# A change to a kernel

A Trainium2 kernel in raw Bass. Each change is traced through the code before it is run; then its result is given, and at the end why.

## The inputs

From the reference program:

~~~python
kernel_name = 'mk_xattn_ffn_d2_seqx_r8_37a8e2'
~~~

The reference program's inputs, by name, type and shape:

~~~text
x: float32 [16, 56, 256]
ctx_1024: float32 [16, 1500, 128]
L0_xattn_Wq: float32 [256, 256]
L0_xattn_bq: float32 [256]
L0_xattn_Wk: float32 [128, 256]
L0_xattn_bk: float32 [256]
L0_xattn_Wv: float32 [128, 256]
L0_xattn_bv: float32 [256]
L0_xattn_Wkv_dca: float32 [128, 512]
L0_xattn_bkv_dca: float32 [512]
L0_xattn_qn_w: float32 [16]
L0_xattn_qn_b: float32 [16]
L0_xattn_kn_w: float32 [16]
L0_xattn_kn_b: float32 [16]
L0_xattn_kn_dca_w: float32 [16]
L0_xattn_kn_dca_b: float32 [16]
L0_xattn_Wo: float32 [256, 256]
L0_xattn_bo: float32 [256]
L0_ffn_input_ids: int32 [4, 128]
L0_ffn_gate_w: float32 [16, 256]
L0_ffn_gate_b: float32 [16]
L0_ffn_W1: float32 [16, 176, 256]
L0_ffn_W3: float32 [16, 176, 256]
L0_ffn_W2: float32 [16, 256, 176]
L0_ffn_Ws1: float32 [176, 256]
L0_ffn_Ws3: float32 [176, 256]
L0_ffn_Ws2: float32 [256, 176]
L1_xattn_Wq: float32 [256, 2048]
L1_xattn_Wk: float32 [128, 2048]
L1_xattn_Wv: float32 [128, 2048]
L1_xattn_Wo: float32 [2048, 256]
L1_xattn_gq: float32 [128]
L1_xattn_gk: float32 [128]
L1_ffn_w_gate: float32 [832, 256]
L1_ffn_w_up: float32 [832, 256]
L1_ffn_w_down: float32 [256, 832]
~~~

## The kernel

This version passes the check below. Parts that the changes do not touch are left out, as marked.

~~~python
from contextlib import ExitStack
import numpy as np
import concourse.bass as bass
from concourse import mybir
F32 = mybir.dt.float32
BF16 = mybir.dt.bfloat16
F32R = mybir.dt.float32r
U32 = mybir.dt.uint32
ALU = mybir.AluOpType
ACT = mybir.ActivationFunctionType
X = mybir.AxisListType.X
P = 128
B, NQ, D = 16, 56, 256
C, H = 128, 16
HQ = H * NQ
HALF = HQ // 2
SEQ, DCA = 1500, 16
NK = 12
TT = 2 * NQ
NT = B // 2
T = B * NQ
HD0, HD1 = D // H, 128
E, CAP, FF = 16, 128, 176
FI = 832
FT = 7
LASTF = FI - 6 * P
# ... lines 27 to 33 left out
MAGIC = 12582912.0
class Shared:
    pass
def first_splits(nc, g, ctx):
    sb = lambda n, s, d=F32: ctx.enter_context(nc.sbuf_tensor(f"n_{n}", s, d))
    N = lambda n: g.sem(f"n_{n}")
# ... lines 40 to 81 left out
def phase_keys(nc, g):
    with ExitStack() as ctx:
        sb = lambda n, s, d=F32: ctx.enter_context(nc.sbuf_tensor(f"n_{n}", s, d))
        N = lambda n: g.sem(f"n_{n}")
# ... lines 86 to 92 left out
        rs, eps0 = sb("rs", [P, NK, H]), sb("eps0", [P, 1])
        v1 = [sb(f"v1{i}", [P, NK, H, HD0 + 1]) for i in range(2)]
        kT = [sb(f"kT{i}", [P, 2, SEQ0]) for i in range(2)]
        slot = [ctx.enter_context(nc.psum_tensor(f"n_slot{i}", [P, 1024], F32)) for i in range(3)]
# ... lines 97 to 104 left out
        y_stored, v_stored, k_stored = two("y_stored"), two("v_stored"), two("k_stored")
# ... lines 106 to 115 left out
        def run(engine, step):
# ... lines 117 to 122 left out
            step(B - 1, 1, B // 2 - 1)
# ... lines 124 to 129 stand in the diff
                sp.wait_ge(y_split, b + 1)
                sp.dma_start(g.yhdram[b], yh[i][:, :].bitcast(F32)).then_inc(y_stored[i], 16)
                sp.dma_start(g.yldram[b], yl[i][:, :].bitcast(F32)).then_inc(y_stored[i], 16)
                if not isinstance(b, int) or b < B - 2:
                    sp.dma_start(yT[i][:, :], g.a["ctxT"][b + 2]).then_inc(yT_in[i], 16)
                sp.wait_ge(v_copied, NK * b + NK)
                sp.dma_start(g.vdram[b], v1[i][:, :, :, :].rearrange("p j h d -> p (j h d)")).then_inc(v_stored[i], 16)
                sp.wait_ge(kT_copied, NK * b + NK)
                sp.dma_start(g.kTdram[b], kT[i][:, :, :]).then_inc(k_stored[i], 16)
# ... lines 139 to 189 left out
        def _(pe):
            pe.wait_ge(w_split, 2)
            def step(b, i, pair):
                if held(b):
                    pe.wait_ge(y_split, b + 1)
                def squared_heads(j, s):
                    n, unit = rows1(j), 2 * (NK * b + j) + s
                    high, low = yh[i][:, j * P:j * P + n], yl[i][:, j * P:j * P + n]
                    if later(unit - 2):
                        pe.wait_ge(slot_free, unit - 2)
                    for c in range(0, 1024, 512):
                        cols = slice(1024 * s + c, 1024 * s + c + 512)
                        dst = slot[(2 * j + s) % 3][0:n, c:c + 512]
# ... lines 203 to 206 left out
                for j in range(NK):
                    if held(b):
                        squared_heads(j, 0)
                        n, t = rows0(j), NK * b + j
                        high, low = yh[i][:, j * P:j * P + n], yl[i][:, j * P:j * P + n]
# ... lines 212 to 317 left out
def phase_layernorm(nc, g, name, weights=False):
    with ExitStack() as ctx:
# ... lines 320 to 326 stand in the diff
            @block.sync
            def _(sp):
                for c in range(2):
                    load_wq(sp, g, c)
# ... lines 331 to 369 stand in the diff
        sb = lambda n, s, d=F32: ctx.enter_context(nc.sbuf_tensor(f"q0_{n}", s, d))
        S = lambda n: g.sem(f"q0_{n}")
        dif, wqa = sb("dif", [P, P]), sb("wqa", [P, 2, D])
        eps = sb("eps", [P, 1])
        qa, qc, sq, rq, qw = [[sb(f"{n}{i}", [P, T]) for i in range(2)] for n in ("qa", "qc", "sq", "rq", "qw")]
        q4 = sb("q4", [P, 4, T], F32R)
        ps = [ctx.enter_context(nc.psum_tensor(f"q0_ps{i}", [P, 2, 512], F32)) for i in range(4)]
# ... lines 377 to 465 left out
def phase_dca(nc, g):
    NKD = B * DCA
    GB = 4
    with ExitStack() as ctx:
        sb = lambda n, s, d=F32: ctx.enter_context(nc.sbuf_tensor(f"d_{n}", s, d))
        S = lambda n: g.sem(f"d_{n}")
# ... lines 472 to 482 left out
        sc = [ctx.enter_context(nc.psum_tensor(f"d_sc{i}", [P, 1024], F32)) for i in range(2)]
        pt, pv = [ctx.enter_context(nc.psum_tensor(f"d_{n}", [P, 512], F32)) for n in ("pt", "pv")]
        po = [ctx.enter_context(nc.psum_tensor(f"d_po{i}", [P, 512], F32)) for i in range(2)]
# ... lines 486 to 646 left out
    sb = lambda n, s, d=F32: ctx.enter_context(nc.sbuf_tensor(f"q1_{n}", s, d))
# ... lines 648 to 654 left out
    w, high, low = g.wq[c % 2][:, :, :], g.wqh[c % 2][:, :, :], g.wql[c % 2][:, :, :]
# ... lines 656 to 659 left out
def phase_queries1(nc, g):
    UNITS = NC * NT
    TR, HL, BACK = 3, 4, NT + 4
    with ExitStack() as ctx:
        sb = lambda n, s, d=F32: ctx.enter_context(nc.sbuf_tensor(f"q1_{n}", s, d))
        S = lambda n: g.sem(f"q1_{n}")
# ... lines 666 to 676 left out
        po = [ctx.enter_context(nc.psum_tensor(f"q1_po{i}", [P, 512], F32)) for i in range(2)]
# ... lines 678 to 683 left out
        out_psum, copied, q0_high, q0_split = S("out_psum"), S("copied"), S("q0_high"), S("q0_split")
# ... lines 685 to 858 left out
    sb = lambda n, s, d=F32: ctx.enter_context(nc.sbuf_tensor(f"a1_{n}", s, d))
# ... lines 860 to 865 left out
    sb = lambda n, s: ctx.enter_context(nc.sbuf_tensor(f"p1_{n}", s, F32))
# ... lines 867 to 885 left out
    rows = lambda j: P if j < NK - 1 else KR1
# ... lines 887 to 896 left out
        sb = lambda n, s, d=F32: ctx.enter_context(nc.sbuf_tensor(f"a1_{n}", s, d))
# ... lines 898 to 903 left out
        rden, on, oT = sb("rden", [P, FT]), sb("on", [P, FT, C]), sb("oT", [P, HQ])
# ... lines 905 to 907 left out
        N = lambda n: g.sem(f"a1_{n}")
# ... lines 909 to 1149 left out
            def step(b, pair, i, front, nxt, back, end):
                last = isinstance(b, int) and b == B
                if nxt:
                    low_q(b + 1, 1 - i)
                for j in range(NK):
                    n = rows(j)
                    if back and not (last and j in DVE_LAST) and not (isinstance(b, int) and b == B - 1 and j in DVE_END):
                        if j == 0 or last and j == 1:
                            pool.wait_ge(mb_ready, 2 * b)
                        pool.tensor_tensor(S[1 - i][0:n, j, :], S[1 - i][0:n, j, :], (Q if last else mb)[0:n, :], ALU.subtract)\
                            .then_inc(shifted, 1)
# ... lines 1161 to 1227 left out
    sb = lambda n, s: ctx.enter_context(nc.sbuf_tensor(f"a0_{n}", s, F32))
# ... lines 1229 to 1234 left out
    g.c0_in, g.w_in, g.b_in = [g.sem(f"a0_{n}") for n in ("c_in", "w_in", "b_in")]
# ... lines 1236 to 1251 left out
def phase_attention0(nc, g):
    rows = lambda j: P if j < NK - 1 else KR0
# ... lines 1254 to 1258 left out
    with ExitStack() as ctx:
        sb = lambda n, s, d=F32: ctx.enter_context(nc.sbuf_tensor(f"a0_{n}", s, d))
        two = lambda n, s, d=F32: [sb(f"{n}{i}", s, d) for i in range(2)]
        N = lambda n: g.sem(f"a0_{n}")
# ... lines 1263 to 1272 left out
        c_in, sel_set, ob_zero = g.c0_in, N("sel_set"), N("ob_zero")
# ... lines 1274 to 1291 left out
            def step(p, i, pair):
                if held(p + 1) and held(p):
                    if later(p):
                        sp.wait_ge(p_used, NK * p)
                    load_values(sp, g, p + 1, 1 - i)
                if held(p + 2) and held(p + 1):
                    sp.wait_ge(k_low, 3 * (p + 1) + 3)
                    load_keys(sp, g, p + 2)
                if held(p + 3) and held(p + 1):
                    sp.wait_ge(ql_built, 2 * (p + 1) + 2)
                    sp.dma_start(qc[1 - i][:, :, :], g.qcdram[p + 3]).then_inc(qc_in[1 - i], 16)
# ... lines 1303 to 1310 left out
        def _(pe):
# ... lines 1312 to 1338 left out
            def scores(b, i, j):
# ... lines 1340 to 1344 left out
                for half in range(2):
# ... lines 1346 to 1349 left out
                    dst = sc[(2 * j + half) % 3][0:n, 0:HALF]
# ... lines 1351 to 1378 left out
            def step(p, i, pair):
                for s in range(0, NK, 2):
                    if held(p):
                        scores(p, i, s)
                    groups(p, i, BETWEEN.get(s, ()))
                    if held(p):
                        scores(p, i, s + 1)
                    if s == NK - 2 and held(p + 1):
                        max_rows(p + 1)
                    if s == NK - 2 and held(p - 1):
                        denominators(p - 1)
                    groups(p, i, BEHIND.get(s, ()))
                    for j in (s - PV, s - PV + 1):
                        if s >= PV and held(p):
                            products(p, i, pair, j)
                        if s < PV and held(p - 1):
                            products(p - 1, 1 - i, pair - 1 + i, j + NK)
                    groups(p, i, LAST.get(s, ()))
# ... lines 1397 to 1406 left out
            def step(p, i, pair):
                for s in range(NK):
                    if held(p):
                        n, t = rows(s), NK * p + s
                        for unit in range(2):
                            act.wait_ge(s_ready, 2 * t + unit + 1)
                            if unit == 0 and later(t - 3):
                                act.wait_ge(p_used, t - 3)
                            act.activation(pr[0:n, s % 4, unit, :], sc[(2 * s + unit) % 3][0:n, 0:HALF], ACT.Exp).then_inc(p_ready, 1)
                    if s < 3 and held(p + 1):
                        high(p + 1, 1 - i, s)
            run(act, step)
        @block.gpsimd
        def _(pool):
            def low(b, i, chunk):
# ... lines 1422 to 1443 left out
            def step(p, i, pair):
                if held(p - 2):
                    divide(p - 2)
                for s in range(NK):
                    if s < 3 and held(p + 1):
                        low(p + 1, 1 - i, s)
                    if s in (6, 7) and held(p + 2):
                        spread_high(p + 2, i, pair + 1, s % 2)
                    if s in (8, 9) and held(p + 1):
                        spread_low(p + 1, 1 - i, s % 2)
# ... lines 1454 to 1505 left out
def phase_project0(nc, g):
    with ExitStack() as ctx:
        sb = lambda n, s, d=F32: ctx.enter_context(nc.sbuf_tensor(f"p0_{n}", s, d))
        N = lambda n: g.sem(f"p0_{n}")
        wr, wo, bv, bo, od, bvs = g.wr, g.wo, g.bv, g.bo, g.od, sb("bvs", [P, 2])
        po = [ctx.enter_context(nc.psum_tensor(f"p0_po{i}", [P, 512], F32)) for i in range(4)]
# ... lines 1512 to 1515 left out
        def _(pe):
            pe.wait_ge(w_in, 32)
            for m in range(NT // 2):
                if m == 0:
                    pe.wait_ge(od_ready, 2)
                for i in range(2):
                    t = 2 * m + i
                    dst = po[m][0:TT, i * D:(i + 1) * D]
# ... lines 1524 to 1530 left out
        def _(dve):
# ... lines 1532 to 1539 left out
            for m in range(NT // 2):
                dve.wait_ge(o_psum, m + 1)
                xs = g.x[:, 2 * m:2 * m + 2, :]
                dve.tensor_tensor(xs, xs, po[m][0:TT, :].rearrange("p (a n) -> p a n", a=2), ALU.add).then_inc(added, 1)
def phase_project1(nc, g):
    with ExitStack() as ctx:
        sb = lambda n, s, d=F32: ctx.enter_context(nc.sbuf_tensor(f"p1_{n}", s, d))
        N = lambda n: g.sem(f"p1_{n}")
# ... lines 1548 to 1550 left out
        ps = [ctx.enter_context(nc.psum_tensor(f"p1_ps{i}", [P, 512], F32)) for i in range(8)]
# ... lines 1552 to 1584 left out
        def _(dve):
# ... lines 1586 to 1593 left out
            for m in range(NT // 2):
                dve.wait_ge(back, m + 1)
                xs = g.x[:, 2 * m:2 * m + 2, :]
                dve.tensor_tensor(xs, xs, ps[m][0:TT, :].rearrange("p (a n) -> p a n", a=2), ALU.add).then_inc(added, 1)
def phase_moe(nc, g):
    SLOTS = E * CAP
    NOE = 99.0
    with ExitStack() as ctx:
# ... lines 1602 to 1626 stand in the diff
        side = N("side_steps")
        xT_psum, xT_ready, gu_psum, e_tanh, gated, h_ready, hT_psum, hT_ready, y_psum, y_ready = [
            N(n) for n in ("xT_psum", "xT_ready", "gu_psum", "e_tanh", "gated", "h_ready", "hT_psum", "hT_ready",
# ... lines 1630 to 1636 stand in the diff
        def stages(step):
# ... lines 1638 to 1640 left out
            for n in range(E, E + 3):
                step(n, n // 2, n % 2)
        at_stage = lambda n, lag: not isinstance(n, int) or lag <= n < E + lag
        @block.sync
        def _(sp):
            def load_w(lo, hi, sem):
                sp.dma_start(w13[:, lo:hi, :, :, :], g.a["W13"][:, lo:hi]).then_inc(sem, 16)
# ... lines 1648 to 1656 stand in the diff
            for i in range(2):
                sp.dma_start(xe[i][:, :], xbuf[i * CAP:(i + 1) * CAP, :]).then_inc(x_in[i], 16)
            with sp.Fori(0, E // 2 - 1) as u:
# ... lines 1660 to 1689 stand in the diff
                                   start=(k == 0), stop=(k == 1), skip_group_check=True)
# ... lines 1691 to 1722 left out
            at = lambda t, e: t[:, e:e + 1] if isinstance(e, int) else t[:, bass.ds(e, 1)]
# ... lines 1724 to 1760 left out
            with pe.Fori(0, E // 2 - 2) as u:
                for i in range(2):
                    step(2 * u + 4 + i, u + 2, i)
            for _ in s:
# ... lines 1765 to 1770 stand in the diff
            act.activation(ln[:, :, :], up[:, :, :], ACT.Ln).then_inc(act_steps, 1)
            act.wait_ge(steps, 8)
            act.activation(sc[:, :, :], sc[:, :, :], ACT.Sqrt).then_inc(act_steps, 1)
# ... lines 1774 to 1781 left out
            def step(n, pair, i):
                if at_stage(n, 1):
                    e = n - 1
                    act.wait_ge(gu_psum, e + 1)
                    if from_(n, 3):
                        act.wait_ge(gated, e - 1)
                    act.activation(th[1 - i][:, :], bGU[1 - i][:, 0:FF], ACT.Tanh, scale=0.5).then_inc(e_tanh, 1)
                if at_stage(n, 2):
                    e = n - 2
                    act.wait_ge(hT_psum, e + 1)
                    if from_(n, 4):
                        act.wait_ge(y_psum, e - 1)
                    act.activation(heT[i][:, 0, :], bH[i][:, 0:P], ACT.Copy).then_inc(hT_ready, 1)
                    act.activation(heT[i][0:FB, 1, :], bH[i][0:FB, P:2 * P], ACT.Copy).then_inc(hT_ready, 1)
                if at_stage(n, 3):
                    e = n - 3
                    act.wait_ge(y_psum, e + 1)
# ... lines 1799 to 1807 stand in the diff
                for i in range(2):
# ... lines 1809 to 1812 left out
        def _(dve):
            at = [0]
            def step(ins):
                at[0] += 1
                ins.then_inc(steps, 1)
                dve.wait_ge(steps, at[0])
            def bt(col):
                return col.unsqueeze(2).broadcast_to([TT, NT, E])
            def be(row):
# ... lines 1822 to 1828 stand in the diff
            dve.wait_ge(act_steps, 1)
            step(dve.tensor_scalar(a3(up), a3(ex), 1.0, None, ALU.add))
            step(dve.tensor_scalar(a3(dd), a3(up), 1.0, 1e-30, ALU.subtract, ALU.max))
            dve.reciprocal(a3(sk), a3(dd)).then_inc(side, 1)
            dve.tensor_scalar(a3(tmp), a3(up), 1.0, None, ALU.is_equal).then_inc(side, 1)
# ... lines 1834 to 1864 left out
            step(dve.tensor_copy(a3(pos), ps[0][0:TT, 0:NT * E].rearrange("p (t e) -> p t e", e=E)))
            for k in range(2):
                dve.tensor_tensor(a3(tmp if k else up), a3(oh[k]), a3(pos), ALU.mult).then_inc(side, 1)
                dve.wait_ge(side, 9 + 2 * k)
                dve.tensor_reduce(ps_[:, k, :], a3(tmp if k else up), X, ALU.add).then_inc(side, 1)
# ... lines 1870 to 1886 stand in the diff
                for half in range(2):
                    t_ = ts[0:m, half * HALF:(half + 1) * HALF]
                    h_ = hs[0:m, part, half * HALF:(half + 1) * HALF]
# ... lines 1890 to 1893 left out
                    dve.tensor_tensor(h_, h_, ps[3 + half][0:m, 0:HALF], ALU.mult).then_inc(sh_steps, 1)
            for t in range(NT):
                dve.wait_ge(sh_out, t + 1)
                dve.scalar_tensor_tensor(out=g.x[:, t, :], in0=ps[5 + t % 2][0:TT, 0:D], scalar=0.5, in1=g.x[:, t, :],
# ... lines 1898 to 1903 stand in the diff
                    dve.tensor_copy(xeT[i][:, :], bT[i][:, 0:2 * P]).then_inc(xT_ready, 1)
                if at_stage(n, 1):
                    e = n - 1
                    dve.wait_ge(e_tanh, e + 1)
                    if from_(n, 3):
                        dve.wait_ge(hT_psum, e - 1)
                    dve.scalar_tensor_tensor(out=he[1 - i][:, :], in0=th[1 - i][:, :], scalar=1.0,
                                             in1=bGU[1 - i][:, 0:FF], op0=ALU.add, op1=ALU.mult).then_inc(gated, 1)
                    dve.wait_ge(gated, e + 1)
                    dve.tensor_tensor(he[1 - i][:, :], he[1 - i][:, :], bGU[1 - i][:, FF:2 * FF], ALU.mult)\
                       .then_inc(h_ready, 1)
            s = stages(step)
            next(s)
            with dve.Fori(0, E // 2 - 2) as u:
                for i in range(2):
                    step(2 * u + 4 + i, u + 2, i)
            for _ in s:
# ... lines 1921 to 1931 stand in the diff
    g.wf = [sb("wg", [P, 2, FI]), sb("wu", [P, 2, FI]), sb("wd", [P, FT, D])]
    g.wq = [sb("wgq", [P, 2, FI], BF16), sb("wuq", [P, 2, FI], BF16), sb("wdq", [P, FT, D], BF16)]
    g.wabs, g.wm, g.wsc = sb("wabs", [P, 3]), sb("wm", [P, 3]), sb("wsc", [P, 3])
    g.wb_in, g.wd_zero, g.wabs_sums = g.sem("b_w_in"), g.sem("b_wd_zero"), g.sem("b_wabs_sums")
    g.wsum_psum, g.w_steps = g.sem("b_wsum_psum"), g.sem("b_w_steps")
# ... lines 1937 to 1943 left out
def sum_ternary(dve, g):
    dve.wait_ge(g.wb_in, 64)
    for m in range(3):
        dve.tensor_reduce(g.wabs[:, m:m + 1], g.wf[m][:, :, :], mybir.AxisListType.XY, ALU.add,
                          apply_absolute_value=True).then_inc(g.wabs_sums, 1)
# ... lines 1949 to 1961 left out
def phase_bitlinear(nc, g):
    with ExitStack() as ctx:
        sb = lambda n, s, d=F32: ctx.enter_context(nc.sbuf_tensor(f"b_{n}", s, d))
        N = lambda n: g.sem(f"b_{n}")
        wq, wm, w_steps = g.wq, g.wm, g.w_steps
        ma, sx, sg, cc = sb("ma", [TT, NT]), sb("sx", [TT, NT]), sb("sg", [TT, NT]), sb("cc", [TT, NT])
# ... lines 1968 to 1987 stand in the diff
            for half in range(2):
                sp.wait_ge(added, 4 * half + 4)
                sp.dma_start(o[:, 4 * half:4 * half + 4, :], g.x[:, 4 * half:4 * half + 4, :]).then_inc(stored, 16)
# ... lines 1991 to 2002 stand in the diff
                for m in range(2):
                    for lo, hi in FC:
                        for k in range(2):
                            mm = pe.matmul(pgu[m][0:TT, lo:hi], xqT[:, k, bass.ds(t * TT, TT)], wq[m][:, k, lo:hi],
                                           start=(k == 0), stop=(k == 1))
# ... lines 2008 to 2013 stand in the diff
                pe.wait_ge(hT_ready, 3 * t)
                for f in range(FT):
                    n = P if f < FT - 1 else LASTF
                    lo = f * TT if f < 4 else 512 + (f - 4) * TT
                    mm = pe.transpose(pt[0:n, lo:lo + TT], hh[i][:, f * P:f * P + n], g.ident[0:TT, 0:TT])
                mm.then_inc(hT_psum, 1)
                pe.wait_ge(hT_ready, 3 * t + 3)
                pe.wait_ge(added, t)
                for f in range(FT):
# ... lines 2023 to 2052 stand in the diff
                transposed(t)
# ... lines 2054 to 2087 stand in the diff
                dve.wait_ge(tanh_ready, t + 1)
                if not isinstance(t, int) or t >= 2:
                    dve.wait_ge(hT_psum, t - 1)
                dve.scalar_tensor_tensor(out=h[:, :], in0=th[:, :], scalar=1.0, in1=pgu[0][0:TT, 0:FI],
                                         op0=ALU.add, op1=ALU.mult).then_inc(h_steps, 1)
# ... lines 2093 to 2095 left out
                dve.tensor_reduce(m[:, 0:1], h[:, :], X, ALU.max, apply_absolute_value=True).then_inc(h_steps, 1)
                dve.wait_ge(h_steps, HS * t + 3)
                dve.tensor_scalar(m[:, 1:2], m[:, 0:1], c, 1e-5, ALU.mult, ALU.max).then_inc(h_steps, 1)
                dve.wait_ge(h_steps, HS * t + 4)
# ... lines 2100 to 2118 stand in the diff
                for i in range(2):
                    quantised(2 * u + 1 + i, 1 - i)
# ... lines 2121 to 2124 left out
def phase_setup(nc, g):
    loaded = g.sem("loaded")
    with nc.Block() as block:
        @block.sync
        def _(sp):
            items = [(g.x, g.a["x"]), (g.ident, g.a["ident"]), (g.ones, g.a["ones"]),
# ... lines 2131 to 2137 stand in the diff
    with ExitStack() as ctx:
        sb = lambda n, s, d=F32: ctx.enter_context(nc.sbuf_tensor(n, s, d))
        g = Shared()
        g.a, g.out = a, out
        g.sem = nc.alloc_semaphore
        g.x = sb("x", [TT, NT, D])
        g.rk = sb("rk", [P, B, NK, H])
# ... lines 2145 to 2158 stand in the diff
                    nc.sbuf_tensor(f"{name}_xnT", [P, 2, T], F32) as g.xnT:
                phase_layernorm(nc, g, name, weights)
# ... lines 2161 to 2188 left out
def laid_out(i):
    rows = lambda w: w.reshape(2, P, -1).transpose(1, 0, 2)
# ... lines 2191 to 2234 left out
    a["gw"] = rows(i["L0_ffn_gate_w"].T)
    a["gb"] = np.broadcast_to(i["L0_ffn_gate_b"], (TT, E))
    a["eid"] = np.broadcast_to(np.arange(E, dtype=np.float32) - 99, (TT, E))
# ... lines 2238 to 2243 stand in the diff
def kernel(**inputs):
# ... lines 2245 to 2257 left out
~~~

## The check

Each version is built for the chip and then run in the instruction-level simulator with its race detector on. The run must end, and the outputs must be finite and agree with the reference within bounds. A version can fail by a data race, a semaphore race, a deadlock, NaN or inf, wrong values, a read of memory that it has not written, or a refusal by the build. The simulator fills memory that was never written with NaN and refuses most reads of bytes that still belong to an earlier tile.

## Change 1, to the kernel above

~~~diff
--- before.py
+++ after.py
@@ -124,6 +124,8 @@
             step(B, 0, B // 2)
         @block.sync
         def _(sp):
+            sp.dma_start(g.xbuf[0:E * CAP, :], g.a["empty"]).then_inc(g.empty_out, 16)
+            sp.dma_start(g.ypairs[0:2 * T, :], g.a["zeros"]).then_inc(g.empty_out, 16)
             def step(b, i, pair):
                 if not held(b):
                     return
@@ -320,7 +322,8 @@
         sb = lambda n, s, d=F32: ctx.enter_context(nc.sbuf_tensor(f"{name}_{n}", s, d))
         st, mv, rs = sb("st", [TT, NT, 6]), sb("mv", [TT, NT, 2]), sb("rs", [TT, NT])
         ps = [ctx.enter_context(nc.psum_tensor(f"{name}_ps{i}", [P, 512], F32)) for i in range(4)]
-        stats, std, xn_ready = g.sem(f"{name}_stats"), g.sem(f"{name}_std"), g.sem(f"{name}_xn_ready")
+        stats, xn_ready = g.sem(f"{name}_stats"), g.sem(f"{name}_xn_ready")
+        std = [g.sem(f"{name}_std{half}") for half in range(2)]
         tr, copied = g.sem(f"{name}_tr"), g.sem(f"{name}_copied")
         block = ctx.enter_context(nc.Block())
         if weights:
@@ -331,39 +334,44 @@
             @block.gpsimd
             def _(pool):
                 split_wq(pool, g, 0)
+        HT = NT // 2
+        tiles = lambda half: slice(HT * half, HT * half + HT)
         @block.vector
         def _(dve):
-            for t in range(NT):
-                dve.bn_stats(st[:, t, :], g.x[:, t, :]).then_inc(stats, 1)
-            dve.wait_ge(stats, NT)
-            for t in range(NT):
-                dve.bn_aggr(mv[:, t, :], st[:, t, :]).then_inc(stats, 1)
-            dve.wait_ge(stats, 2 * NT)
-            dve.tensor_scalar(rs[:, :], mv[:, :, 1], 1e-5, None, ALU.add).then_inc(std, 1)
-            dve.wait_ge(std, 2)
-            dve.reciprocal(rs[:, :], rs[:, :]).then_inc(std, 1)
-            dve.wait_ge(std, 3)
-            for t in range(NT):
-                dve.tensor_scalar(g.xn[:, t, :], g.x[:, t, :], mv[:, t, 0:1], rs[:, t:t + 1],
-                                  ALU.subtract, ALU.mult).then_inc(xn_ready, 1)
+            for half in range(2):
+                for t in range(HT * half, HT * half + HT):
+                    dve.bn_stats(st[:, t, :], g.x[:, t, :]).then_inc(stats, 1)
+                dve.wait_ge(stats, NT * half + HT)
+                for t in range(HT * half, HT * half + HT):
+                    dve.bn_aggr(mv[:, t, :], st[:, t, :]).then_inc(stats, 1)
+                dve.wait_ge(stats, NT * half + NT)
+                dve.tensor_scalar(rs[:, tiles(half)], mv[:, tiles(half), 1], 1e-5, None, ALU.add).then_inc(std[half], 1)
+            for half in range(2):
+                dve.wait_ge(std[half], 2)
+                dve.reciprocal(rs[:, tiles(half)], rs[:, tiles(half)]).then_inc(std[half], 1)
+                dve.wait_ge(std[half], 3)
+                for t in range(HT * half, HT * half + HT):
+                    dve.tensor_scalar(g.xn[:, t, :], g.x[:, t, :], mv[:, t, 0:1], rs[:, t:t + 1],
+                                      ALU.subtract, ALU.mult).then_inc(xn_ready, 1)
             for n in range(0, 4, 2):
                 dve.wait_ge(tr, n + 1)
-                dve.tensor_copy(g.xnT[:, n // 2, 0:HALF], ps[n][:, 0:HALF]).then_inc(copied, 1)
+                dve.tensor_copy(g.xnT[:, 0, n // 2 * HALF:(n // 2 + 1) * HALF], ps[n][:, 0:HALF]).then_inc(copied, 1)
         @block.scalar
         def _(act):
-            act.wait_ge(std, 1)
-            act.activation(rs[:, :], rs[:, :], ACT.Sqrt).then_inc(std, 1)
+            for half in range(2):
+                act.wait_ge(std[half], 1)
+                act.activation(rs[:, tiles(half)], rs[:, tiles(half)], ACT.Sqrt).then_inc(std[half], 1)
             for n in range(1, 4, 2):
                 act.wait_ge(tr, n + 1)
-                act.activation(g.xnT[:, n // 2, HALF:T], ps[n][:, 0:HALF], ACT.Copy).then_inc(copied, 1)
+                act.activation(g.xnT[:, 1, n // 2 * HALF:(n // 2 + 1) * HALF], ps[n][:, 0:HALF], ACT.Copy).then_inc(copied, 1)
         @block.tensor
         def _(pe):
             for n in range(4):
-                k, half = n // 2, n % 2
-                pe.wait_ge(xn_ready, 4 * half + 4)
-                for t in range(4):
+                k, half = n % 2, n // 2
+                pe.wait_ge(xn_ready, HT * (half + 1))
+                for t in range(HT):
                     mm = pe.transpose(ps[n][:, t * TT:(t + 1) * TT],
-                                      g.xn[:, 4 * half + t, k * P:(k + 1) * P], g.ident[0:TT, 0:TT])
+                                      g.xn[:, HT * half + t, k * P:(k + 1) * P], g.ident[0:TT, 0:TT])
                 mm.then_inc(tr, 1)
 def phase_queries0(nc, g):
     with ExitStack() as ctx:
@@ -1602,25 +1610,26 @@
         sb = lambda n, s, d=F32: ctx.enter_context(nc.sbuf_tensor(f"m_{n}", s, d))
         N = lambda n: g.sem(f"m_{n}")
         r3 = lambda n: sb(n, [TT, NT, E])
-        gw, gb, eid, trash, low = g.router
+        gw, gb, eid, trash, low, pair_id = g.router
         lg, ab, ex, up, ln, dd, sc, sk = [r3(n) for n in ("lg", "ab", "ex", "up", "ln", "dd", "sc", "sk")]
         oh, tmp, A, pos = [r3("oh0"), r3("oh1")], r3("tmp"), r3("A"), r3("pos")
         mcol, ei, w, den = sb("mcol", [TT, NT]), sb("ei", [TT, 2, NT]), sb("w", [TT, 2, NT]), sb("den", [TT, NT])
-        ps_, valid, base, sidx, gidx = [sb(n, [TT, 2, NT]) for n in ("pcol", "valid", "base", "sidx", "gidx")]
-        su, gu = sb("su", [TT, 2 * NT], U32), sb("gu", [TT, 2 * NT], U32)
-        zero = sb("zero", [P, 2048])
+        ps_, valid, base, sidx = [sb(n, [TT, 2, NT]) for n in ("pcol", "valid", "base", "sidx")]
+        su, slot_pair = sb("su", [TT, 2 * NT], U32), sb("slot_pair", [P, E], U32)
+        rows = sb("rows", [TT, 2, NT, D + 1])
         FB = FF - P
         w13 = sb("w13", [P, E + 1, 2, 2, FF])
         w2a, w2b = sb("w2a", [P, E + 1, D]), sb("w2b", [FB, E + 1, D])
-        xe, xeT, ye = [[sb(f"{n}{i}", [P, 2 * P]) for i in range(2)] for n in ("xe", "xeT", "ye")]
+        xe = [sb(f"xe{i}", [P, D + 1]) for i in range(2)]
+        xeT, ye = [[sb(f"{n}{i}", [P, 2 * P]) for i in range(2)] for n in ("xeT", "ye")]
         th, he = [[sb(f"{n}{i}", [P, FF]) for i in range(2)] for n in ("th", "he")]
         heT = [sb(f"heT{i}", [P, 2, P]) for i in range(2)]
         hs, ts = sb("hs", [P, 2, T]), sb("ts", [P, T])
-        yg = sb("yg", [TT, 2 * NT, D])
+        yg = sb("yg", [TT, 2, NT, D])
         ps = [ctx.enter_context(nc.psum_tensor(f"m_ps{i}", [P, 512], F32)) for i in range(8)]
         c_in, w_in, x_in = g.router_in, [N("w_in0"), N("w_in1")], [N("x_in0"), N("x_in1")]
         shared_in = N("shared_in")
-        zeroed, zero_out, scattered = N("zeroed"), N("zero_out"), N("scattered")
+        rows_ready, scattered, pair_ready = N("rows_ready"), N("scattered"), N("pair_ready")
         gathered = [N("gathered0"), N("gathered1")]
         lg_psum, act_steps, steps, count_psum = N("lg_psum"), N("act_steps"), N("router_steps"), N("count_psum")
         sh_psum, sh_tanh, sh_steps, sh_out, sh_added = N("sh_psum"), N("sh_tanh"), N("sh_steps"), N("sh_out"), N("sh_added")
@@ -1630,7 +1639,7 @@
                            "y_psum", "y_ready")]
         y_stored, summed = [N("y_stored0"), N("y_stored1")], N("summed")
         block = ctx.enter_context(nc.Block())
-        xbuf, ybuf = g.xbuf, g.ybuf
+        xbuf, ypairs = g.xbuf, g.ypairs
         bT, bGU, bH, bY = [(ps[k], ps[k + 1]) for k in (0, 2, 4, 6)]
         SPLIT = [(0, E // 2), (E // 2, E)]
         from_ = lambda e, least: not isinstance(e, int) or e >= least
@@ -1648,9 +1657,6 @@
                 sp.dma_start(w2a[:, lo:hi, :], g.a["W2a"][:, lo:hi]).then_inc(sem, 16)
                 sp.dma_start(w2b[:, lo:hi, :], g.a["W2b"][:, lo:hi]).then_inc(sem, 16)
             load_w(E, E + 1, shared_in)
-            sp.wait_ge(zeroed, 1)
-            for n in range(0, SLOTS, 1024):
-                sp.dma_start(xbuf[n:n + 1024, :].rearrange("(p a) d -> p (a d)", p=P), zero[:, :]).then_inc(zero_out, 16)
             for n in range(2):
                 load_w(*SPLIT[n], w_in[n])
             sp.wait_ge(scattered, 16 * 2 * NT)
@@ -1660,30 +1666,39 @@
                 for i in range(2):
                     e = 2 * u + i
                     sp.wait_ge(xT_psum, e + 1)
+                    sp.wait_ge(pair_ready, e + 1)
                     sp.dma_start(xe[i][:, :], xbuf[bass.ds((e + 2) * CAP, CAP), :]).then_inc(x_in[i], 16)
+            for i in range(2):
+                sp.wait_ge(y_stored[i], 16 * (E // 2))
+            by_tile = ypairs[0:2 * T, :].rearrange("(k t p) d -> p k t d", k=2, t=NT)
+            for n in range(2):
+                for k in range(2):
+                    sp.dma_start(yg[:, k, 4 * n:4 * n + 4, :], by_tile[:, k, 4 * n:4 * n + 4, :]).then_inc(gathered[n], 16)
         @block.gpsimd
         def _(pool):
-            pool.memset(zero[:, :], 0.0).then_inc(zeroed, 1)
-            pool.wait_ge(zero_out, 16 * (SLOTS // 1024))
-            pool.wait_ge(steps, 29)
+            pool.wait_ge(c_in, 16 * 6)
+            pool.tensor_copy(rows[:, :, :, D], pair_id[:, :, :]).then_inc(rows_ready, 1)
+            pool.tensor_tensor(rows[:, 1, :, 0:D], g.xn[:, :, :], g.ones[0:TT, 0:1].unsqueeze(1).broadcast_to([TT, NT, D]),
+                               ALU.mult).then_inc(rows_ready, 1)
+            pool.wait_ge(rows_ready, 3)
+            pool.wait_ge(g.empty_out, 32)
+            pool.wait_ge(steps, 28)
             for t in range(NT):
                 for k in range(2):
                     pool.indirect_dma_start(
                         out=xbuf, out_offset=bass.IndirectOffsetOnAxis(ap=su[:, k * NT + t:k * NT + t + 1], axis=0),
-                        in_=g.xn[:, t, :], in_offset=None).then_inc(scattered, 16)
+                        in_=rows[:, k, t, :], in_offset=None).then_inc(scattered, 16)
+            for e in range(E):
+                pool.wait_ge(pair_ready, e + 1)
+                pool.wait_ge(y_ready, e + 1)
+                pool.indirect_dma_start(
+                    out=ypairs, out_offset=bass.IndirectOffsetOnAxis(ap=slot_pair[:, e:e + 1], axis=0),
+                    in_=ye[e % 2][:, :], in_offset=None).then_inc(y_stored[e % 2], 16)
             for i in range(2):
                 pool.wait_ge(y_stored[i], 16 * (E // 2))
-            for t in range(NT):
-                for k in range(2):
-                    n = k * NT + t
-                    pool.indirect_dma_start(
-                        out=yg[:, n, :], out_offset=None, in_=ybuf,
-                        in_offset=bass.IndirectOffsetOnAxis(ap=gu[:, n:n + 1], axis=0)).then_inc(gathered[t // 4], 16)
-            for i in range(2):
-                pool.wait_ge(gathered[i], 16 * NT)
         @block.tensor
         def _(pe):
-            pe.wait_ge(c_in, 16 * 5)
+            pe.wait_ge(c_in, 16 * 6)
             for t in range(NT):
                 for k in range(2):
                     mm = pe.matmul(ps[0][0:TT, t * E:(t + 1) * E], g.xnT[:, k, t * TT:(t + 1) * TT], gw[:, k, :],
@@ -1765,6 +1780,7 @@
                 pass
         @block.scalar
         def _(act):
+            act.activation(rows[:, 0, :, 0:D], g.xn[:, :, :], ACT.Copy).then_inc(rows_ready, 1)
             act.wait_ge(steps, 2)
             act.activation(ex[:, :, :], ab[:, :, :], ACT.Exp, scale=-1.0).then_inc(act_steps, 1)
             act.wait_ge(steps, 3)
@@ -1799,9 +1815,6 @@
                     if from_(n, 5):
                         act.wait_ge(y_stored[1 - i], 16 * (pair - 2 + i))
                     act.activation(ye[1 - i][:, :], bY[1 - i][:, 0:D], ACT.Copy, scale=0.5).then_inc(y_ready, 1)
-                    act.wait_ge(y_ready, e + 1)
-                    act.dma_start(ybuf[e * CAP:(e + 1) * CAP, :] if isinstance(e, int) else ybuf[bass.ds(e * CAP, CAP), :],
-                                  ye[1 - i][:, :]).then_inc(y_stored[1 - i], 16)
             s = stages(step)
             next(s)
             with act.Fori(0, E // 2 - 2) as u:
@@ -1822,7 +1835,7 @@
                 return row.unsqueeze(1).broadcast_to([TT, NT, E])
             a3 = lambda t: t[:, :, :]
             dve.wait_ge(lg_psum, 1)
-            dve.wait_ge(c_in, 16 * 5)
+            dve.wait_ge(c_in, 16 * 6)
             step(dve.tensor_copy(lg[:, :, :], ps[0][0:TT, 0:NT * E].rearrange("p (t e) -> p t e", e=E)))
             step(dve.scalar_tensor_tensor(out=a3(ab), in0=a3(lg), scalar=-1.0, in1=a3(lg), op0=ALU.mult,
                                           op1=ALU.max))
@@ -1870,17 +1883,14 @@
             dve.wait_ge(side, 12)
             step(dve.tensor_scalar(a3(valid), a3(ps_), float(CAP), None, ALU.is_lt))
             step(dve.tensor_scalar(a3(base), a3(ei), NOE, float(CAP), ALU.add, ALU.mult))
-            step(dve.tensor_tensor(a3(gidx), a3(ps_), a3(valid), ALU.mult))
             step(dve.tensor_tensor(a3(sidx), a3(base), a3(ps_), ALU.add))
-            dve.tensor_tensor(a3(gidx), a3(gidx), a3(base), ALU.add).then_inc(side, 1)
             dve.tensor_tensor(a3(sidx), a3(sidx), a3(trash), ALU.subtract).then_inc(side, 1)
-            dve.wait_ge(side, 14)
+            dve.wait_ge(side, 13)
             step(dve.tensor_tensor(a3(sidx), a3(sidx), a3(valid), ALU.mult))
             step(dve.tensor_tensor(a3(sidx), a3(sidx), a3(trash), ALU.add))
-            dve.tensor_copy(gu[:, :], gidx[:, :, :].rearrange("p k t -> p (k t)")).then_inc(side, 1)
             step(dve.tensor_copy(su[:, :], sidx[:, :, :].rearrange("p k t -> p (k t)")))
             dve.tensor_tensor(a3(w), a3(w), a3(valid), ALU.mult).then_inc(side, 1)
-            dve.wait_ge(side, 16)
+            dve.wait_ge(side, 14)
             dve.tensor_tensor(a3(w), a3(w), den[:, :].unsqueeze(1).broadcast_to([TT, 2, NT]), ALU.mult).then_inc(side, 1)
             for part in range(2):
                 m = FB if part else P
@@ -1898,6 +1908,9 @@
                                          op0=ALU.mult, op1=ALU.add).then_inc(sh_added, 1)
             def step(n, pair, i):
                 if at_stage(n, 0):
+                    dve.wait_ge(x_in[i], 16 * pair + 16)
+                    dve.tensor_copy(slot_pair[:, n:n + 1] if isinstance(n, int) else slot_pair[:, bass.ds(n, 1)],
+                                    xe[i][:, D:D + 1]).then_inc(pair_ready, 1)
                     dve.wait_ge(xT_psum, n + 1)
                     if from_(n, 2):
                         dve.wait_ge(gu_psum, n - 1)
@@ -1921,11 +1934,10 @@
                 pass
             for t in range(NT):
                 for k in range(2):
-                    n = k * NT + t
-                    dve.wait_ge(gathered[t // 4], 16 * NT)
+                    dve.wait_ge(gathered[t // 4], 32)
                     if t or k:
                         dve.wait_ge(summed, 2 * t + k)
-                    dve.scalar_tensor_tensor(out=g.x[:, t, :], in0=yg[:, n, :], scalar=w[:, k, t:t + 1],
+                    dve.scalar_tensor_tensor(out=g.x[:, t, :], in0=yg[:, k, t, :], scalar=w[:, k, t:t + 1],
                                              in1=g.x[:, t, :], op0=ALU.mult, op1=ALU.add).then_inc(summed, 1)
 def ternary_weights(nc, g, ctx):
     sb = lambda n, s, d=F32: ctx.enter_context(nc.sbuf_tensor(f"b_{n}", s, d))
@@ -1968,20 +1980,21 @@
         xq = sb("xq", [TT, NT, D])
         xqT = sb("xqT", [P, 2, T], BF16)
         th = sb("th", [TT, FI])
-        hh, hm = [sb(f"hh{i}", [TT, FI]) for i in range(2)], [sb(f"hm{i}", [TT, 4]) for i in range(2)]
+        hh, hm = [sb(f"hh{i}", [TT, FI]) for i in range(2)], [sb(f"hm{i}", [TT, 5]) for i in range(2)]
         hT = sb("hT", [P, FT, TT], BF16)
         pgu = [ctx.enter_context(nc.psum_tensor(f"b_pgu{i}", [P, 1024], F32)) for i in range(2)]
         pt = ctx.enter_context(nc.psum_tensor("b_pt", [P, 1024], F32))
         pd = ctx.enter_context(nc.psum_tensor("b_pd", [P, 512], F32))
         pw = ctx.enter_context(nc.psum_tensor("b_pw", [P, 512], F32))
-        rounded = N("rounded")
-        x_steps, xT_psum, xT_ready = N("x_steps"), N("xT_psum"), N("xT_ready")
+        magic, magic_set, xT_act = sb("magic", [P, 1]), N("magic_set"), N("xT_act")
+        x_quant, x_steps, xT_psum, xT_ready = N("x_quant"), N("x_steps"), N("xT_psum"), N("xT_ready")
         gu_psum, tanh_ready, h_steps, hT_psum, hT_ready, d_psum, added, stored = [
             N(n) for n in ("gu_psum", "tanh_ready", "h_steps", "hT_psum", "hT_ready", "d_psum", "added", "stored")]
         block = ctx.enter_context(nc.Block())
         h_sc = N("h_scaled")
-        HS = 7
+        HS, HT = 6, NT // 2
         FC = [(0, 512), (512, FI)]
+        turned = [pt[:, 0:512], pt[:, 512:1024], pd[:, :], pw[:, :]]
         @block.sync
         def _(sp):
             o = g.out.rearrange("b q d -> (b q) d").rearrange("(t p) d -> p t d", p=TT)
@@ -1991,12 +2004,11 @@
             sp.wait_ge(stored, 32)
         @block.tensor
         def _(pe):
-            pe.wait_ge(x_steps, 13)
             for n in range(4):
-                k, half = n // 2, n % 2
-                bank = [pt[:, 0:512], pt[:, 512:1024], pd[:, :], pw[:, :]][n]
+                k, half = n % 2, n // 2
+                pe.wait_ge(x_quant, HT * half + HT)
                 for t in range(4):
-                    mm = pe.transpose(bank[:, t * TT:(t + 1) * TT], xq[:, 4 * half + t, k * P:(k + 1) * P],
+                    mm = pe.transpose(turned[n][:, t * TT:(t + 1) * TT], xq[:, 4 * half + t, k * P:(k + 1) * P],
                                       g.ident[0:TT, 0:TT])
                 mm.then_inc(xT_psum, 1)
             def gate_up(t):
@@ -2008,6 +2020,9 @@
                 mm.then_inc(gu_psum, 1)
             def tile(t, i, last):
                 if not last:
+                    if isinstance(t, int) and t == 0:
+                        pe.wait_ge(xT_ready, 2)
+                        pe.wait_ge(xT_act, 2)
                     pe.wait_ge(h_steps, HS * t + 2)
                     gate_up(t + 1)
                 pe.wait_ge(h_steps, HS * t + HS)
@@ -2023,30 +2038,36 @@
                     n = P if f < FT - 1 else LASTF
                     mm = pe.matmul(pd[0:TT, 0:D], hT[0:n, f, :], wq[2][0:n, f, :], start=(f == 0), stop=(f == FT - 1))
                 mm.then_inc(d_psum, 1)
-            pe.wait_ge(w_steps, 12)
-            pe.wait_ge(xT_ready, 4)
+            pe.wait_ge(w_steps, 11)
+            pe.wait_ge(xT_ready, 1)
+            pe.wait_ge(xT_act, 1)
             gate_up(0)
-            with pe.Fori(0, NT // 2 - 1) as u:
-                for i in range(2):
-                    tile(2 * u + i, i, False)
-            tile(NT - 2, 0, False)
+            for t in range(NT - 1):
+                tile(t, t % 2, False)
             tile(NT - 1, 1, True)
         @block.scalar
         def _(act):
             def tanh(t, first):
                 act.wait_ge(gu_psum, t + 1)
                 if first:
-                    act.wait_ge(x_steps, 15)
+                    act.wait_ge(x_steps, 10)
                 else:
                     act.wait_ge(h_steps, HS * (t - 1) + 1)
                 act.activation(th[:, :], pgu[0][0:TT, 0:FI], ACT.Tanh, scale=sg[:, bass.ds(t, 1)]).then_inc(tanh_ready, 1)
             def transposed(t):
                 act.wait_ge(d_psum, t)
                 act.wait_ge(hT_psum, t + 1)
-                act.activation(hT[:, 0:4, :].rearrange("p f n -> p (f n)"), pt[:, 0:4 * TT], ACT.Copy).then_inc(hT_ready, 1)
-                act.activation(hT[:, 4:6, :].rearrange("p f n -> p (f n)"), pt[:, 512:512 + 2 * TT], ACT.Copy)\
-                   .then_inc(hT_ready, 1)
-                act.activation(hT[0:LASTF, 6, :], pt[0:LASTF, 512 + 2 * TT:512 + 3 * TT], ACT.Copy).then_inc(hT_ready, 1)
+                act.activation(hT[:, 0:4, :].rearrange("p f n -> p (f n)"), pt[:, 0:4 * TT], ACT.Identity,
+                               bias=magic[:, 0:1]).then_inc(hT_ready, 1)
+                act.activation(hT[:, 4:6, :].rearrange("p f n -> p (f n)"), pt[:, 512:512 + 2 * TT], ACT.Identity,
+                               bias=magic[:, 0:1]).then_inc(hT_ready, 1)
+                act.activation(hT[0:LASTF, 6, :], pt[0:LASTF, 512 + 2 * TT:512 + 3 * TT], ACT.Identity,
+                               bias=magic[0:LASTF, 0:1]).then_inc(hT_ready, 1)
+            act.wait_ge(magic_set, 1)
+            for n in range(1, 4, 2):
+                act.wait_ge(xT_psum, n + 1)
+                act.activation(xqT[:, 1, n // 2 * HALF:(n // 2 + 1) * HALF], turned[n][:, 0:HALF], ACT.Identity,
+                               bias=magic[:, 0:1]).then_inc(xT_act, 1)
             tanh(0, True)
             with act.Fori(0, NT - 1) as t:
                 tanh(t + 1, False)
@@ -2054,34 +2075,33 @@
             transposed(NT - 1)
         @block.vector
         def _(dve):
-            dve.tensor_reduce(ma[:, :], g.xn[:, :, :], X, ALU.max, apply_absolute_value=True).then_inc(x_steps, 1)
-            dve.wait_ge(x_steps, 1)
-            dve.tensor_scalar(ma[:, :], ma[:, :], 1e-5, None, ALU.max).then_inc(x_steps, 1)
-            dve.wait_ge(x_steps, 2)
-            dve.reciprocal(sx[:, :], ma[:, :]).then_inc(x_steps, 1)
-            dve.wait_ge(x_steps, 3)
-            dve.tensor_scalar(sx[:, :], sx[:, :], 127.0, None, ALU.mult).then_inc(x_steps, 1)
-            dve.wait_ge(x_steps, 4)
-            for t in range(NT):
-                ins = dve.tensor_scalar(xq[:, t, :], g.xn[:, t, :], sx[:, t:t + 1], 127.0, ALU.mult, ALU.min)
-                ins.then_inc(x_steps, 1)
-            dve.wait_ge(x_steps, 12)
-            dve.tensor_scalar(xq[:, :, :], xq[:, :, :], -128.0, MAGIC, ALU.max, ALU.add).then_inc(rounded, 1)
-            dve.wait_ge(rounded, 1)
-            dve.tensor_scalar(xq[:, :, :], xq[:, :, :], MAGIC, None, ALU.subtract).then_inc(x_steps, 1)
-            for n in range(4):
-                k, half = n // 2, n % 2
-                bank = [pt[:, 0:512], pt[:, 512:1024], pd[:, :], pw[:, :]][n]
-                dve.wait_ge(xT_psum, n + 1)
-                dve.tensor_copy(xqT[:, k, half * HALF:(half + 1) * HALF], bank[:, 0:HALF]).then_inc(xT_ready, 1)
-            dve.wait_ge(x_steps, 13)
+            dve.memset(magic[:, :], -MAGIC).then_inc(magic_set, 1)
+            def quantise(half):
+                tiles = slice(HT * half, HT * half + HT)
+                at = 4 * half
+                dve.tensor_reduce(ma[:, tiles], g.xn[:, tiles, :], X, ALU.max, apply_absolute_value=True).then_inc(x_steps, 1)
+                dve.wait_ge(x_steps, at + 1)
+                dve.tensor_scalar(ma[:, tiles], ma[:, tiles], 1e-5, None, ALU.max).then_inc(x_steps, 1)
+                dve.wait_ge(x_steps, at + 2)
+                dve.reciprocal(sx[:, tiles], ma[:, tiles]).then_inc(x_steps, 1)
+                dve.wait_ge(x_steps, at + 3)
+                dve.tensor_scalar(sx[:, tiles], sx[:, tiles], 127.0, None, ALU.mult).then_inc(x_steps, 1)
+                dve.wait_ge(x_steps, at + 4)
+                for t in range(HT * half, HT * half + HT):
+                    dve.tensor_scalar(xq[:, t, :], g.xn[:, t, :], sx[:, t:t + 1], MAGIC, ALU.mult, ALU.add).then_inc(x_quant, 1)
+            for half in range(2):
+                quantise(half)
             dve.tensor_scalar(sg[:, :], ma[:, :], wm[0:TT, 0:1], 0.5 / 127.0, ALU.mult, ALU.mult).then_inc(x_steps, 1)
             dve.wait_ge(w_steps, 11)
-            dve.wait_ge(x_steps, 14)
+            dve.wait_ge(x_steps, 9)
             dve.tensor_tensor(cc[:, :], sg[:, :], ma[:, :], ALU.mult).then_inc(x_steps, 1)
-            dve.wait_ge(x_steps, 15)
+            dve.wait_ge(x_steps, 10)
             dve.tensor_scalar(cc[:, :], cc[:, :], wm[0:TT, 1:2], 1.0 / 127.0, ALU.mult, ALU.mult).then_inc(w_steps, 1)
             dve.wait_ge(w_steps, 12)
+            for n in range(0, 4, 2):
+                dve.wait_ge(xT_psum, n + 1)
+                dve.tensor_scalar(xqT[:, 0, n // 2 * HALF:(n // 2 + 1) * HALF], turned[n][:, 0:HALF], MAGIC, None, ALU.subtract)\
+                    .then_inc(xT_ready, 1)
             def quantised(t, i):
                 h, m = hh[i], hm[i]
                 c = cc[:, bass.ds(t, 1)]
@@ -2100,19 +2120,14 @@
                 dve.reciprocal(m[:, 2:3], m[:, 1:2]).then_inc(h_steps, 1)
                 dve.wait_ge(h_steps, HS * t + 5)
                 dve.tensor_scalar(m[:, 3:4], m[:, 2:3], c, 127.0, ALU.mult, ALU.mult).then_inc(h_sc, 1)
-                dve.wait_ge(h_sc, 3 * t + 1)
-                dve.tensor_scalar(h[:, :], h[:, :], m[:, 3:4], 127.0, ALU.mult, ALU.min).then_inc(h_sc, 1)
-                dve.wait_ge(h_sc, 3 * t + 2)
-                dve.tensor_scalar(h[:, :], h[:, :], -128.0, MAGIC, ALU.max, ALU.add).then_inc(h_sc, 1)
-                dve.wait_ge(h_sc, 3 * t + 3)
-                dve.tensor_scalar(h[:, :], h[:, :], MAGIC, None, ALU.subtract).then_inc(h_steps, 1)
-                dve.tensor_scalar(m[:, 2:3], m[:, 1:2], wm[0:TT, 2:3], 1.0 / 127.0, ALU.mult, ALU.mult)\
-                   .then_inc(h_steps, 1)
+                dve.tensor_scalar(m[:, 4:5], m[:, 1:2], wm[0:TT, 2:3], 1.0 / 127.0, ALU.mult, ALU.mult).then_inc(h_sc, 1)
+                dve.wait_ge(h_sc, 2 * t + 2)
+                dve.tensor_scalar(h[:, :], h[:, :], m[:, 3:4], MAGIC, ALU.mult, ALU.add).then_inc(h_steps, 1)
             def add(t, i):
                 dve.wait_ge(d_psum, t + 1)
                 dve.wait_ge(h_steps, HS * t + HS)
                 xs = g.x[:, t, :] if isinstance(t, int) else g.x[:, bass.ds(t, 1), :][:, 0]
-                dve.scalar_tensor_tensor(out=xs, in0=pd[0:TT, 0:D], scalar=hm[i][:, 2:3], in1=xs,
+                dve.scalar_tensor_tensor(out=xs, in0=pd[0:TT, 0:D], scalar=hm[i][:, 4:5], in1=xs,
                                          op0=ALU.mult, op1=ALU.add).then_inc(added, 1)
             quantised(0, 0)
             with dve.Fori(0, NT // 2 - 1) as u:
@@ -2131,7 +2146,7 @@
                      (g.cen, g.a["cen"]), (g.blk, g.a["blk"]), (g.hmask, g.a["hmask"]), (g.bkdrow, g.a["bkd"])]
             for dst, src in items:
                 sp.dma_start(dst[tuple(slice(None) for _ in dst.shape)], src).then_inc(loaded, 16)
-            for dst, src in zip(g.router, ("gw", "gb", "eid", "trash", "low")):
+            for dst, src in zip(g.router, ("gw", "gb", "eid", "trash", "low", "pair")):
                 sp.dma_start(dst[tuple(slice(None) for _ in dst.shape)], g.a[src]).then_inc(g.router_in, 16)
             sp.wait_ge(loaded, 16 * len(items))
 def build(nc, a, out):
@@ -2145,14 +2160,15 @@
         g.ident, g.ones = sb("ident", [P, P]), sb("ones", [P, P])
         g.cen, g.blk, g.hmask = sb("cen", [P, P]), sb("blk", [P, P]), sb("hmask", [P, 8])
         g.bkdrow = sb("bkdrow", [1, D])
-        g.router = [sb("gw", [P, 2, E]), sb("gb", [TT, E]), sb("eid", [TT, E]), sb("trash", [TT, 2, NT]), sb("low", [TT, TT])]
+        g.router = [sb("gw", [P, 2, E]), sb("gb", [TT, E]), sb("eid", [TT, E]), sb("trash", [TT, 2, NT]), sb("low", [TT, TT]), sb("pair", [TT, 2, NT])]
         g.router_in = g.sem("router_in")
         g.qdram, g.odram = [nc.dram_tensor(f"{n}dram", [B, P, HQ], F32).ap() for n in ("q", "o")]
         g.qcdram = nc.dram_tensor("qcdram", [B, P, 4, NQ], F32).ap()
         g.kTdram = nc.dram_tensor("kTdram", [B, P, 2, SEQ0], F32).ap()
         g.vdram = nc.dram_tensor("vdram", [B, P, NK * H * (HD0 + 1)], F32).ap()
-        g.xbuf = nc.dram_tensor("xbuf", [E * CAP + 2 * T, D], F32).ap()
-        g.ybuf = nc.dram_tensor("ybuf", [E * CAP, D], F32).ap()
+        g.xbuf = nc.dram_tensor("xbuf", [E * CAP + 2 * T, D + 1], F32).ap()
+        g.ypairs = nc.dram_tensor("ypairs", [2 * T + E * CAP, D], F32).ap()
+        g.empty_out = g.sem("empty_out")
         g.yhdram, g.yldram = [nc.dram_tensor(f"{n}dram", [B, P, SEQ], F32).ap() for n in ("yh", "yl")]
         def with_normed(name, *phases, weights=False):
             with nc.sbuf_tensor(f"{name}_xn", [TT, NT, D], F32) as g.xn, \
@@ -2238,6 +2254,10 @@
     token = np.arange(NT)[None, None, :] * TT + np.arange(TT)[:, None, None]
     a["WgT"], a["WuT"] = rows(i["L1_ffn_w_gate"].T), rows(i["L1_ffn_w_up"].T)
     a["WdT"] = i["L1_ffn_w_down"].T
+    a["pair"] = (np.arange(2)[None, :, None] * T + token).astype(np.float32)
+    a["empty"] = np.zeros((E * CAP, D + 1), np.float32)
+    a["empty"][:, D] = 2 * T + np.arange(E * CAP)
+    a["zeros"] = np.zeros((2 * T, D), np.float32)
     a["trash"] = (E * CAP + 2 * token + np.arange(2)[None, :, None]).astype(np.float32)
     return a
 _OUTS = [((B, NQ, D), "float32")]
~~~

### Trace

1. Hunks in order.
- `phase_keys` sync: two DRAM-to-DRAM fills, `xbuf` from `empty` and `ypairs` rows 0 to 2T from `zeros`, on `g.empty_out`.
- `phase_layernorm`: the work is split in halves, `std` becomes two semaphores, and the order of k and half in `ps[n]` and `xnT` is swapped.
- `phase_moe` allocation: `zero`, `gidx`, `gu` leave; `rows`, `slot_pair`, `pair_id` come; `xe` has 257 columns and `yg` a new shape.
- moe sync, Pool, ACT: zero fill removed, rows carry a pair number, the result is scattered by Pool into `ypairs`, the gather is a plain DMA.
- moe DVE: one `step` and two `side` increments fewer, `pair_ready` added.
- `phase_bitlinear`: quantise by halves, MAGIC removed after the transpose, `HS` 7 to 6, `hm` 5 wide, PE loop unrolled.
- Setup, build and `laid_out`: `pair`, `empty`, `zeros`, `ypairs`, `empty_out`.

2. Fills. `xbuf[0:2048, :]` is [2048, 257] and `empty` is `(E * CAP, D + 1)`; `ypairs[0:1792]` is [1792, 256] and so is `zeros`. `g.empty_out` is created in `build` with the buffers. Could a scatter overtake a fill? Pool has `pool.wait_ge(g.empty_out, 32)`, the full sum of both, before its first scatter. Both DMAs share the semaphore, but only the total is waited for, so no partial count can mislead.

3. Layernorm counts. HT is 4, NT 8. Half 0: four bn_stats reach 4, wait 4, four bn_aggr reach 8, wait `NT * 0 + NT` = 8. Half 1: 12 and 16, waits 12 and 16. `std[half]`: DVE 1, ACT waits 1 and makes 2, reciprocal waits 2 and makes 3, DVE waits 3. Each half has its own chain, so half 1's add cannot satisfy half 0's wait for the Sqrt. That is what the split semaphore is for.

4. Layernorm transposes. n = 0: k 0, half 0; n = 1: k 1, half 0; n = 2: k 0, half 1; n = 3: k 1, half 1. PE waits xn_ready 4, 4, 8, 8. DVE takes n = 0, 2 into `xnT[:, 0, ...]` at 0:448 and 448:896; ACT takes n = 1, 3 into `xnT[:, 1, ...]`. All four quarters are written, from four different banks.

5. Moe rows. `rows[:, :, :, D]` takes `pair_id` after c_in 96, six router DMAs. Pool fills k = 1 from `g.xn` times ones, broadcast to [112, 8, 256], all in SBUF; ACT fills k = 0. Three increments, and Pool waits `rows_ready, 3`, the total, so both engines' writes are complete before the DMA reads.

6. Router counts. The `gidx` step leaves, so the `su` copy moves from 29 to 28, and Pool waits 28. `side`: 12 before, sidx subtract 13, wait 13; w times valid 14, wait 14; last product 15. Does a later printed line want 16 or 17? None does; lines 1890 to 1893 are left out, in the shared-expert loop. The final sum reads `w` long after, behind waits on later DVE work.

7. Expert stream. DVE at n waits `x_in[i]` at 16*pair+16: n = 0: 16 on x_in[0]; n = 4: pair 2, 48, the third load; n = 15: pair 7, 128. It copies column 256 to `slot_pair` column n, float to U32, at most 1792 + 2047 = 3839, exact and inside ypairs' 3840 rows. Sync reloads `xe[i]` with e + 2 after xT_psum e+1 and pair_ready e+1, so both readers are done. Last u = 6 loads expert 15. PE's use of `xe` is in left-out lines.

8. Result scatter. Pool for e waits pair_ready and y_ready e+1, then stores `ye[e % 2]` on `y_stored[e % 2]`. ACT at n = 5 (pair 2, i 1) is about to write ye[0] for e = 2 and waits y_stored[0] at 16*(2-2+1) = 16: the store of e = 0. At n = 6 it writes ye[1] for e = 3 and waits y_stored[1] at 16. At n = 18: pair 9, i 0, e = 15, wait 112, the seventh store on ye[1]. Only one store is in flight per semaphore. Is there a cycle? Pool needs DVE and ACT; ACT needs only older stores; no DVE line in the expert steps waits for Pool.

9. Are indices unique? Taken slots hold k*T + token, empty ones 2T + slot, so no two rows of a scatter collide; the Trainium skill's page on DMA requires this of an indirect scatter. Dropped pairs keep the zero rows, and `w` has been multiplied by valid.

10. Gather. Sync waits 128 on both y_stored, then reads `(k t p)` with 2*8*112 = 1792 rows, matching the pair number k*T + t*112 + p. Two DMAs per `gathered[n]`; DVE waits 32. Zero fills precede through Pool's wait.

11. Space in moe. `rows` is 16448 bytes per partition, `zero` gave back 8192. Visible tensors of the phase come to roughly 144 KB, the visible shared ones about 40 KB. Other allocations are left out, so no exact total; nothing printed shows an overflow. The semaphore total cannot be formed either; the growth is a handful.

12. Bitlinear quantise. at = 0: x_steps 1 to 4; at = 4: 5 to 8. `x_quant` 4 then 8; PE waits 4, 4, 8, 8. sg is 9, cc 10, waits 9 and 10; tanh's first wait is 10. |x*sx| stays at 127 up to rounding error, so dropping the clips changes no rounded integer. Fp32 transposes carry MAGIC + integer; the PSUM page says transposes write the input dtype uncast. The subtraction then gives exact small integers for bf16.

13. MAGIC bias. `magic` is set by DVE; ACT waits `magic_set, 1` before its first Identity, and `[0:LASTF, 0:1]` is 64 partitions like its output. By the ScalarE page scale and bias are one fma, so the result is exact, and Identity is cheap filler in the sets.

14. Banks and PE. DVE empties turned[0] and turned[2], ACT [1] and [3]. `gate_up(0)` reads columns 0:112, which need n = 0 and 1: waits 1 and 1. Tile 0 waits 2 and 2 before writing pt and pd. PE waits w_steps 11 rather than 12; the twelfth is `cc`, which only DVE reads, and `quantised` starts after DVE's own wait for 12.

15. h_steps per tile: two products, reduce 3, max 4, reciprocal 5, rounded h 6 = HS. h_sc: m3 is 2t+1, m4 2t+2, wait 2t+2 before h. `add` reads m[:, 4:5], written by then and inside the five columns. Step t = 3: waits 20 for the next gate_up, 24 for h. PE tiles 0 to 6 use t % 2, tile 7 uses 1. hT_ready still rises by 3 a tile.

16. Weighing. No step left a fault. The riskiest new access is the scatter of `ye` by `slot_pair` against the reload of `xe`, closed by `sp.wait_ge(pair_ready, e + 1)` and Pool's own wait on `pair_ready`. Residual doubt lies in space and semaphore totals and the left-out PE lines. The forecast is a pass.

Verdict before the run: it passes the check (chance of passing: 83 in 100).

### Result

The version passed the check. It also gave the right result on a Trainium2 chip.

## Why change 1 passed

A near version failed with a semaphore race:

~~~text
SemaphoreRace: PE (I-18574) waits for semaphore $186 b_xT_ready >= 2, which can be met by Activation (I-18794) (incremented it to 1), DVE (I-18867) (incremented it to 2) and also by DVE (I-18867) (incremented it to 2), DVE (I-18869) (incremented it to 3): on hardware the wait may pass after either.
~~~

From that version to this one (the hunks that bear on the fault; 3 others are left out):

~~~diff
--- before.py
+++ after.py
@@ -1987,5 +1987,5 @@
         pd = ctx.enter_context(nc.psum_tensor("b_pd", [P, 512], F32))
         pw = ctx.enter_context(nc.psum_tensor("b_pw", [P, 512], F32))
-        magic, magic_set = sb("magic", [P, 1]), N("magic_set")
+        magic, magic_set, xT_act = sb("magic", [P, 1]), N("magic_set"), N("xT_act")
         x_quant, x_steps, xT_psum, xT_ready = N("x_quant"), N("x_steps"), N("xT_psum"), N("xT_ready")
         gu_psum, tanh_ready, h_steps, hT_psum, hT_ready, d_psum, added, stored = [
@@ -2022,5 +2022,6 @@
                 if not last:
                     if isinstance(t, int) and t == 0:
-                        pe.wait_ge(xT_ready, 4)
+                        pe.wait_ge(xT_ready, 2)
+                        pe.wait_ge(xT_act, 2)
                     pe.wait_ge(h_steps, HS * t + 2)
                     gate_up(t + 1)
@@ -2039,5 +2040,6 @@
                 mm.then_inc(d_psum, 1)
             pe.wait_ge(w_steps, 11)
-            pe.wait_ge(xT_ready, 2)
+            pe.wait_ge(xT_ready, 1)
+            pe.wait_ge(xT_act, 1)
             gate_up(0)
             for t in range(NT - 1):
@@ -2066,5 +2068,5 @@
                 act.wait_ge(xT_psum, n + 1)
                 act.activation(xqT[:, 1, n // 2 * HALF:(n // 2 + 1) * HALF], turned[n][:, 0:HALF], ACT.Identity,
-                               bias=magic[:, 0:1]).then_inc(xT_ready, 1)
+                               bias=magic[:, 0:1]).then_inc(xT_act, 1)
             tanh(0, True)
             with act.Fori(0, NT - 1) as t:
~~~

The easiest place to break is the split copy of the transposed `xq`. DVE fills `xqT[:, 0, ...]` from n = 0 and 2, Activation fills `xqT[:, 1, ...]` from n = 1 and 3, and nothing orders the copies of one engine against those of the other. `gate_up(0)` reads columns 0:112 of both k, so it needs n = 0 and n = 1.

In the near version both engines incremented `xT_ready` and PE waited `pe.wait_ge(xT_ready, 2)`. The message names PE (I-18574) and two ways to reach 2: Activation (I-18794) then DVE (I-18867), or DVE (I-18867) then DVE (I-18869). The second way, n = 0 and n = 2, leaves n = 1 possibly uncopied.

Here Activation increments `xT_act`, and PE waits `pe.wait_ge(xT_ready, 1)` and `pe.wait_ge(xT_act, 1)`. Each semaphore has one incrementing engine, which takes its copies in order, so each count names one copy. Before `gate_up(1)` the waits are 2 and 2, both full totals. The rule, that a wait must not be reachable by different increments, comes from the message.

The kernel before the change was protected otherwise: DVE alone made all four increments and PE waited for the total, `pe.wait_ge(xT_ready, 4)`.

The trace in hindsight. The forecast was right. Step 14 decided the place: it gives the waits 1 and 1 with the copies they need, then 2 and 2, but never asks whether one shared count could be met by the wrong engine. Step 3 did reason that way, about `std[half]`. Step 16 named the `ye` scatter as riskiest instead of this wait. The pass settles step 11's doubt about space and semaphores for the build, step 6's about `side` in lines 1890 to 1893, and step 7's about PE's use of `xe`; those three rested on left-out lines.

To carry over. When copies that one engine made are shared out between two, check every partial wait on their common semaphore: list which increments can reach that count, and give each engine its own semaphore unless only the full total is awaited, or each increment that a wait does not count is ordered after that wait or after the increments it counts.
